# A change to a kernel

A Trainium2 kernel in raw Bass. Each change is traced through the code before it is run; then its result is given, and at the end why.

## The inputs

The reference program's inputs, by name, type and shape:

~~~text
L0_attn_x: float32 [8, 512, 128]
L0_attn_wq: float32 [128, 128]
L0_attn_bq: float32 [128]
L0_attn_wk: float32 [128, 128]
L0_attn_bk: float32 [128]
L0_attn_wv: float32 [128, 128]
L0_attn_bv: float32 [128]
L0_attn_wp: float32 [128, 128]
L0_attn_bp: float32 [128]
L0_ffn_weight: float32 [128, 128]
L0_ffn_bias: float32 [128]
~~~

## The kernel

This version passes the check below. Parts that the changes do not touch are left out, as marked.

~~~python
from contextlib import ExitStack
import numpy as np
import concourse.bass as bass
from concourse import mybir
F32 = mybir.dt.float32
F32R = mybir.dt.float32r
BF16 = mybir.dt.bfloat16
U32 = mybir.dt.uint32
ALU = mybir.AluOpType
ACT = mybir.ActivationFunctionType
X = mybir.AxisListType.X
P = 128
BLOCK = 32
# ... lines 14 to 16 left out
N_HEAD = 16
# ... lines 18 to 21 left out
def build_layer(nc, x, xT_in, proj_wT, ffn_w, bias_cols, bias_rows, tables, out):
    B, T, C = x.shape
    H, D = N_HEAD, C // N_HEAD
    NT = T // P
    NP = H // 2
    NG = H // 4
    SLOTS = 10
    NB = C // BLOCK
    VW = 32
# ... lines 31 to 33 left out
    with ExitStack() as ctx:
# ... lines 35 to 38 left out
        def sem(name):
            return ctx.enter_context(nc.semaphore(name))
# ... lines 41 to 60 left out
        ks = [sb(f"ks{i}", [P, NP, 2, T], F32R) for i in range(2)]
# ... lines 62 to 64 left out
        prob = [sb(f"prob{i}", [P, SLOTS, T]) for i in range(2)]
# ... lines 66 to 68 left out
        backT = sb("backT", [P, T])
# ... lines 70 to 73 left out
        rstd = sb("rstd", [P, 2, NT])
        nmr = sb("nmr", [P, 2, NT])
        x1 = sb("x1", [P, NT, P])
# ... lines 77 to 79 left out
        mxs = sb("mxs", [P, NT * NB])
        mxi = sb("mxi", [P, NT * NB])
        xq = sb("xq", [P, NT * NB, BLOCK])
        mag = sb("mag", [P, 2, NT * NB, BLOCK])
        rnd = sb("rnd", [P, 2, NT * NB, BLOCK])
        x2 = sb("x2", [P, NT, P])
# ... lines 86 to 91 left out
        ones_in = [sem(f"ones_in{i}") for i in range(2)]
# ... lines 93 to 101 left out
        ones_set = sem("ones_set")
# ... lines 103 to 125 left out
        nmr1_done = sem("nmr1_done")
        x1_done = sem("x1_done")
        amax_done = sem("amax_done")
        mxs_done = sem("mxs_done")
        mxi_done = sem("mxi_done")
        xq_done = sem("xq_done")
# ... lines 132 to 138 stand in the diff
        x1b_done = sem("x1b_done")
        st2_done = sem("st2_done")
        mv2_done = sem("mv2_done")
        vpe2_done = sem("vpe2_done")
        rstd2_done = sem("rstd2_done")
        nmr2_done = sem("nmr2_done")
        x2_done = sem("x2_done")
# ... lines 146 to 148 left out
        EXP_SCALE = float(np.float32(1.0 / np.sqrt(D)))
        N_FIRST, N_CONST = 4, 3
        PARTS_OUT = (16 * 3, 16 * 2)
        Q_STACKED, K_STACKED = 16 * 6, 16 * 4
        MISC = [((0, 1), "linear"), ((0, 3), "max"), ((0, 5), "q"), ((0, 7), "v"), ((0, 9), "y"),
# ... lines 154 to 169 stand in the diff
        FIRST_LOOPED, END_LOOPED = 2, B - 3
        def is_at(b, *ns):
            return isinstance(b, int) and b in ns
        def has_front(b):
            return not is_at(b, B - 2, B - 1)
        def misc_order(b):
# ... lines 176 to 182 stand in the diff
                if first and (what in BACK or what == "y" and g == 0):
                    if what == "y_back":
                        order.append(((g, k), "weights"))
                    continue
                order.append(((g, k), what))
            return order
        def place(what, g=None):
            return [at for at, w in MISC if w == what and g in (None, at[0])][0]
        class Use:
# ... lines 192 to 195 left out
            def filled(self, eng):
                eng.wait_ge(self.full, self.before + 1)
            def emptied(self, eng):
                eng.wait_ge(self.free, self.before + 1)
            def take(self, eng):
                if not (isinstance(self.before, int) and self.before == 0):
                    eng.wait_ge(self.free, self.before)
        BEFORE = {what: Use(i, (0, 0)) for i, what in enumerate(["q0", "k0", "v", "q1", "k1", "max"])}
        def uses_before(b):
            counts = [len(BEFORE)] + [len(misc_order(a)) for a in range(b)]
            return [sum((n + 1 - bank) // 2 for n in counts) for bank in range(2)]
        def misc_use(b, what, g=None):
            at = [place_at for place_at, _ in misc_order(b)].index(place(what, g))
            if isinstance(b, int):
                return Use(at, uses_before(b))
# ... lines 211 to 217 stand in the diff
            return max_ps[m % 3], m - before
        def head(g, c):
            return 2 * g + c // 2, c % 2
        def at_hand(eng, count):
# ... lines 222 to 224 left out
            eng.reg_mov(reg, count)
            return eng.snap(reg)
# ... lines 227 to 230 left out
        def send_max_rows(sp, b, g, use, par):
            use.emptied(sp)
            for s in range(2):
                sp.dma_start(qs[par][64 * s + 32:64 * s + 33, 2 * g:2 * g + 2, :].bitcast(F32),
                             maxrow[8 * s:8 * s + 8, g % 2, :].bitcast(F32)).then_inc(maxrow_in, 16)
        def load_residual(sp, b):
            if not (is_at(b, 0)):
                sp.wait_ge(mv1_done, b)
            sp.dma_start(x_res[:, :, :], x_tiles[b]).then_inc(res_loaded, 16)
        def write_parts(sp, f, which):
            dram = (q_dram, k_dram)[which]
            ready = at_hand(sp, 2 * f + 1 + which)
            if not is_at(f, 0):
                sp.wait_ge((q_stacked, k_stacked)[which], (Q_STACKED, K_STACKED)[which] * f)
            sp.wait_ge(lo_done, ready)
            for part, src in enumerate((part_hi[:, which, :].bitcast(F32), rot_b[:, which, :],
                                        part_hi[:, which, :].bitcast(F32))[:3 - which]):
                sp.dma_start(dram[part].rearrange("d h t -> (d h) t"), src).then_inc(parts_out[which], 16)
        def stack(sp, f, par, which):
            dram = (q_dram, k_dram)[which]
            arrived = at_hand(sp, PARTS_OUT[which] * (f + 1))
            if is_at(f, 0, 1):
                sp.wait_ge(cleared_stacks, 3 * (f + 1))
            elif which == 0:
                sp.wait_ge(exp_full, NG * SLOTS * (f - 1))
            sp.wait_ge(parts_out[which], arrived)
            for s in range(2):
                for r in range(2):
                    rows = slice(64 * s + 16 * r, 64 * s + 16 * r + 16)
                    part = r if which == 0 else 0
                    src = dram[part:part + 2, :, NP * s:NP * s + NP, :].rearrange("r d p t -> (r d) p t")
                    if which == 0:
                        sp.dma_start(qs[par][rows, :, :].bitcast(F32), src).then_inc(q_stacked, 16)
                    else:
                        sp.dma_start(ks[par][rows, :, s, :].bitcast(F32), src).then_inc(k_stacked, 16)
                if which == 0:
                    m = 64 * s + 32
# ... lines 268 to 278 stand in the diff
        @block.sync
        def _(sp):
            count_regs[0] = sp.alloc_register("count_at_hand")
            sp.dma_start(xT[0][:, :], xT_in[0]).then_inc(first_in, 16)
            sp.dma_start(wT[:, :, :], proj_wT).then_inc(first_in, 16)
            sp.dma_start(tab[:, 0:2 * T], tables[:, 0:2 * T]).then_inc(const_in, 16)
            sp.dma_start(xT[1][:, :], xT_in[1]).then_inc(x_loaded, 16)
            write_parts(sp, 0, 0)
            stack(sp, 0, 0, 0)
# ... lines 288 to 295 stand in the diff
                if not is_at(b, B - 1):
                    stack(sp, b + 1, 1 - par, 0)
                send_max_rows(sp, b, 1, misc_use(b, "max", 0), par)
                if not is_at(b, 0):
                    load_residual(sp, b - 1)
                if not is_at(b, B - 1):
                    stack(sp, b + 1, 1 - par, 1)
                send_max_rows(sp, b, 2, misc_use(b, "max", 1), par)
                if has_front(b):
                    write_parts(sp, b + 2, 0)
                if not is_at(b, 0, 1):
                    store(sp, b - 2)
                send_max_rows(sp, b, 3, misc_use(b, "max", 2), par)
                if has_front(b):
                    write_parts(sp, b + 2, 1)
                if not is_at(b, B - 1):
                    send_max_rows(sp, b + 1, 0, misc_use(b, "max", 3), 1 - par)
            body(0, 0)
            body(1, 1)
            with sp.Fori(FIRST_LOOPED, END_LOOPED, 2) as i:
                body(i, 0)
                body(i + 1, 1)
            body(B - 2, 0)
# ... lines 319 to 324 stand in the diff
            eng.wait_ge(sine_done, 2 * f + 1 + which)
            eng.tensor_tensor(rot_a[:, which, :], rot_a[:, which, :], rot_b[:, which, :], ALU.add)\
                .then_inc(rotated, 1)
        def split_lo(eng, f, which):
# ... lines 329 to 334 stand in the diff
                use.take(pe)
                for i in range(NT):
                    last = nc.tensor.transpose(use.ps[:, i * P:(i + 1) * P], src(i), ident)
                last.then_inc(use.full, 1)
            def project_front(f, use, w, par):
                if not is_at(f, 0):
# ... lines 341 to 344 left out
            def token_rows(use, source, weights):
                use.take(pe)
                for i in range(NT):
                    last = nc.tensor.matmul(use.ps[:, i * P:(i + 1) * P], source[:, i * P:(i + 1) * P],
                                            weights, start=True, stop=True)
                last.then_inc(use.full, 1)
            def score_unit(b, g, u, par):
                n = SLOTS * NG * b + SLOTS * g + u
                bank, ago = max_bank(g, u)
                if u == 0 and g == 0 and is_at(b, 1):
                    pe.wait_ge(ones_in[1], 16 * 2)
# ... lines 356 to 378 left out
            def softmax_bank(b, g, k, par):
                n = NG * SLOTS * b + SLOTS * g + k
                if k == 0:
                    pe.wait_ge(maxrow_in, 32 * (NG * b + g + 1))
# ... lines 383 to 390 left out
                for c, j, at in parts:
                    p, s = head(g, c)
                    last = nc.tensor.matmul(exp_ps[k % 2][:, at:at + T - j * P],
                                            ks[par][:, p, s, j * P:(j + 1) * P],
                                            qs[par][:, p, j * P:T], start=True, stop=True)
                last.then_inc(exp_full, 1)
            def value_part(b, g, j, par):
# ... lines 398 to 401 left out
                for c in range(4):
# ... lines 403 to 410 left out
                    last = nc.tensor.matmul(val_ps[32 * c:32 * c + VW, j * P:T],
                                            val[par][:, j, 4 * g + c, :], pr, start=j == 0, stop=j == 2,
                                            skip_group_check=True)
                if j == 2:
                    last.then_inc(val_full, 1)
            def turn_max(b, g, use):
                pe.wait_ge(max_done, SLOTS * (NG * b + g + 1))
# ... lines 418 to 420 left out
            def turn_y(b, g, use):
                pe.wait_ge(y_copied, NG * b + g + 1)
# ... lines 423 to 429 left out
            def turn_xd(b, use):
                pe.wait_ge(xd_done, b + 1)
                transposes(use, lambda i: rnd[:, 1, NB * i:NB * (i + 1), :].rearrange("p n c -> p (n c)"))
            def linear(use, turned):
                turned.emptied(pe)
                token_rows(use, backT, fwT[:, :])
# ... lines 436 to 447 left out
            pe.wait_ge(ones_in[0], 16 * 2)
# ... lines 449 to 453 left out
            def body(b, par):
                first = is_at(b, 0)
                order = dict(misc_order(b))
                for g in range(NG):
                    for k in range(SLOTS):
# ... lines 459 to 463 left out
                        if k in (0, 2, 4, 6) and not (first and g == 0):
                            j = (0, 1, 3, 2)[k // 2]
                            if g == 0:
                                value_part(b - 1, NG - 1, j, 1 - par)
                            else:
                                value_part(b, g - 1, j, par)
                        what = order.get((g, k))
                        if what == "max":
                            turn_max(*((b, g + 1) if g < NG - 1 else (b + 1, 0)), misc_use(b, what, g))
                        if what == "y":
                            turn_y(*((b, g - 1) if g > 0 else (b - 1, NG - 1)), misc_use(b, what, g))
                        if what == "v":
                            token_rows(misc_use(b, "v"), xT[1 - par], wT[:, WV, :])
                        if what in ("q", "k"):
                            project_front(b + 2, misc_use(b, what), WQ if what == "q" else WK, par)
                        if what == "weights":
                            turn_weights(misc_use(b, "y_back"))
                        if what == "y_back":
                            turn_y_back(misc_use(b, "y_back"), misc_use(b, "y", 0))
                        if what == "project":
                            project_out(misc_use(b, "project"), misc_use(b, "y_back"))
                        if what == "xd":
                            turn_xd(b - 1, misc_use(b, "xd"))
                        if what == "linear":
                            linear(misc_use(b, "linear"), misc_use(b - 1, "xd"))
            body(0, 0)
            body(1, 1)
            with pe.Fori(FIRST_LOOPED, END_LOOPED, 2) as i:
                body(i, 0)
# ... lines 493 to 502 stand in the diff
            linear(TAIL["linear"], TAIL["xd"])
        @block.scalar
        def _(act):
            def copy_misc(use, dst, width=T):
                use.filled(act)
                nc.scalar.activation(dst, use.ps[:, 0:width], ACT.Copy).then_inc(use.free, 1)
            def swap(f, use, which):
                use.filled(act)
                if not is_at(f, 0):
                    act.wait_ge(parts_out[which], PARTS_OUT[which] * f)
                for to, at in ((0, 64), (64, 0)):
                    last = nc.scalar.activation(rot_b[to:to + 64, which, :], use.ps[at:at + 64, :], ACT.Copy)
                last.then_inc(swapped, 1)
# ... lines 516 to 518 left out
            def max_rows(b, g, use):
                n = NG * b + g
                use.filled(act)
                if not (is_at(b, 0) and g == 0):
                    act.wait_ge(maxrow_in, 32 * n)
                nc.scalar.activation(maxrow[:, g % 2, :], use.ps[0:16, 0:P], ACT.Copy).then_inc(use.free, 1)
            def exponentials(b, g, k):
                n = NG * SLOTS * b + SLOTS * g + k
                act.wait_ge(exp_full, n + 1)
                if k == 0 and not (is_at(b, 0) and g < 2):
                    act.wait_ge(val_full, NG * b + g - 1)
                nc.scalar.activation(prob[g % 2][:, k, :], exp_ps[k % 2][:, :], ACT.Exp,
                                     scale=EXP_SCALE).then_inc(exp_done, 1)
            def copy_y(b, g):
# ... lines 533 to 544 stand in the diff
            act.dma_start(brow[:, :, :], bias_rows).then_inc(const_in, 16)
            act.dma_start(fw[:, :, :], ffn_w.rearrange("o (n c) -> o n c", c=BLOCK)).then_inc(const_in, 16)
            swap(0, BEFORE["q0"], 0)
            swap(0, BEFORE["k0"], 1)
# ... lines 549 to 556 stand in the diff
            max_rows(0, 0, BEFORE["max"])
            def body(b, par):
                order = dict(misc_order(b))
                for g in range(NG):
                    for k in range(SLOTS):
                        exponentials(b, g, k)
                        if order.get((g, k)) == "max":
                            if g < NG - 1:
                                max_rows(b, g + 1, misc_use(b, "max", g))
                            else:
                                max_rows(b + 1, 0, misc_use(b, "max", g))
                        if k == 7 and not (is_at(b, 0) and g == 0):
                            copy_y(*((b, g - 1) if g > 0 else (b - 1, NG - 1)))
                        if has_front(b):
                            if (g, k) == ACT_AT["q_swap"]:
                                swap(b + 2, misc_use(b, "q"), 0)
                            if (g, k) == ACT_AT["k_swap"]:
                                swap(b + 2, misc_use(b, "k"), 1)
                            if (g, k) == ACT_AT["q_hi"]:
                                split_hi(b + 2, 0)
                            if (g, k) == ACT_AT["k_hi"]:
                                split_hi(b + 2, 1)
                        if is_at(b, 0):
                            if (g, k) == ACT_AT["y_back"]:
                                copy_misc(misc_use(b, "y_back"), fwT[:, :], P)
                        else:
# ... lines 583 to 593 stand in the diff
                body(i, 0)
                body(i + 1, 1)
# ... lines 596 to 609 stand in the diff
            ready_reg = dve.alloc_register("stats_ready")
            def rotate_cos(f, use, which):
                dve.wait_ge(swapped, 2 * f + 1 + which)
                w = 2 * which
                V.scalar_tensor_tensor(rot_a[:, which, :], use.ps[:, :], bcol[:, w:w + 1], cos,
                                       ALU.add, ALU.mult).then_inc(use.free, 1)
            def rotate_sin(f, which):
                dve.wait_ge(swapped, 2 * f + 1 + which)
                w = 2 * which + 1
                V.scalar_tensor_tensor(rot_b[:, which, :], rot_b[:, which, :], bcol[:, w:w + 1], sin,
                                       ALU.add, ALU.mult).then_inc(sine_done, 1)
            def set_values(f, use, par):
# ... lines 622 to 624 left out
                else:
                    dve.wait_ge(val_full, NG * (f - 1))
                bias = brow[:, 0, :].rearrange("p (a h d) -> p a h d", a=1, d=D).broadcast_to([P, NT, H, D])
                V.tensor_tensor(val[par][:, :, :, 0:D],
                                use.ps[:, :].rearrange("p (i h d) -> p i h d", i=NT, d=D), bias,
                                ALU.add).then_inc(use.free, 1)
            def row_maxima(b, g, u):
                dve.wait_ge(max_full, SLOTS * NG * b + SLOTS * g + u + 1)
                bank, _ = max_bank(g, u)
                nm = negmax[:, g % 2, :, :, :]
                def reduce(to, scores):
                    return V.tensor_reduce(to, scores, X, ALU.max, negate=True)
# ... lines 637 to 646 left out
            def norm_y(b, g, use):
                use.filled(dve)
                src = use.ps[:, :].rearrange("p (i c w) -> p i c w", i=NT, w=VW)
                V.reciprocal(rden[:, :, :], src[:, :, :, D]).then_inc(rden_set, 1)
                dve.wait_ge(rden_set, NG * b + g + 1)
                r = rden[:, :, :].rearrange("p i (c a) -> p i c a", a=1).broadcast_to([P, NT, 4, D])
                V.tensor_tensor(y_tok[:, :, 4 * g:4 * g + 4, :], src[:, :, :, 0:D], r, ALU.mult)\
                    .then_inc(use.free, 1)
            def add_residual(b, use, h, other, other_ready):
                use.filled(dve)
                dve.wait_ge(other_ready, b + 1)
                if h is x2:
                    dve.wait_ge(stored, 16 * b + 1)
                V.tensor_tensor(h[:, :, :], use.ps[:, :].rearrange("p (i c) -> p i c", i=NT), other[:, :, :],
                                ALU.add).then_inc(use.free, 1)
            def row_stats(b, use, which, h, st_done):
                use.emptied(dve)
                for i in range(NT):
                    last = V.bn_stats(stats[:, which, i, :], h[:, i, :])
                last.then_inc(st_done, 1)
            def moments(b, which, st_done, mv_done):
                ready = b + 1
                if not isinstance(b, int):
                    dve.reg_mov(ready_reg, ready)
                    ready = dve.snap(ready_reg)
                dve.wait_ge(first_in, 16 * N_FIRST)
                dve.wait_ge(st_done, ready)
                for i in range(NT):
                    last = V.bn_aggr(mv[:, which, i, :], stats[:, which, i, :])
                last.then_inc(mv_done, 1)
            def shift(b, which, rstd_done, done):
# ... lines 678 to 683 stand in the diff
                                ALU.max, apply_absolute_value=True).then_inc(amax_done, 1)
                dve.wait_ge(amax_done, b + 1)
                V.tensor_scalar(mxs[:, :], amax[:, :], 1.0 / FP6_MAX, SCALE_FLOOR, ALU.mult, ALU.max)\
                    .then_inc(mxs_done, 1)
                dve.wait_ge(mxs_done, b + 1)
                V.reciprocal(mxi[:, :], mxs[:, :]).then_inc(mxi_done, 1)
            def binades(b):
                dve.wait_ge(xq_done, b + 1)
                V.tensor_scalar(mag[:, 1, :, :].bitcast(U32), xq[:, :, :].bitcast(U32), EXPONENT_BITS, None,
                                ALU.bitwise_and).then_inc(expo_done, 1)
            def magic(b):
                dve.wait_ge(expo_done, b + 1)
                V.tensor_scalar(mag[:, 0, :, :], mag[:, 1, :, :], 1.0, MAGIC, ALU.max, ALU.mult)
                V.tensor_scalar(mag[:, 1, :, :], mag[:, 1, :, :], 1.0, MAGIC_ODD, ALU.max, ALU.mult)\
                    .then_inc(mag_done, 1)
            def lower(b):
                dve.wait_ge(rnd_done, b + 1)
                V.tensor_tensor(rnd[:, 0, :, :], rnd[:, 0, :, :], rnd[:, 1, :, :], ALU.min)\
                    .then_inc(min_done, 1)
            def quantize_weights():
                amx, scl, inv = fw_s[:, 0, :], fw_s[:, 1, :], fw_s[:, 2, :]
                a, m, r, o = (fw_t[:, i, :, :] for i in range(4))
                def spread(v):
                    return v.rearrange("p (n a) -> p n a", a=1).broadcast_to([P, NB, BLOCK])
                def step(n, ins):
                    ins.then_inc(fw_step, 1)
                    dve.wait_ge(fw_step, n)
                step(1, V.tensor_reduce(amx, fw[:, :, :], X, ALU.max, apply_absolute_value=True))
                step(2, V.tensor_scalar(scl, amx, 1.0 / FP6_MAX, SCALE_FLOOR, ALU.mult, ALU.max))
                step(3, V.reciprocal(inv, scl))
                step(4, V.tensor_tensor(a, fw[:, :, :], spread(inv), ALU.mult))
                step(5, V.tensor_scalar(m.bitcast(U32), a.bitcast(U32), EXPONENT_BITS, None, ALU.bitwise_and))
                step(6, V.tensor_scalar(m, m, 1.0, None, ALU.max))
                step(7, V.scalar_tensor_tensor(r, m, MAGIC, a, ALU.mult, ALU.add))
                step(8, V.scalar_tensor_tensor(r, m, -MAGIC, r, ALU.mult, ALU.add))
                step(9, V.scalar_tensor_tensor(o, m, MAGIC_ODD, a, ALU.mult, ALU.add))
                step(10, V.scalar_tensor_tensor(o, m, -MAGIC_ODD, o, ALU.mult, ALU.add))
                step(11, V.tensor_tensor(o, o, r, ALU.min))
                step(12, V.tensor_tensor(o, o, spread(scl), ALU.mult))
            V.memset(ks[0][:, :, 0, :].bitcast(F32), 0.0).then_inc(cleared_stacks, 1)
            dve.wait_ge(first_in, 16 * N_FIRST)
            dve.wait_ge(const_in, 16 * N_CONST)
            for which, use in enumerate((BEFORE["q0"], BEFORE["k0"])):
                rotate_cos(0, use, which)
                rotate_sin(0, which)
                rotate_sum(dve, 0, which)
# ... lines 730 to 739 stand in the diff
                row_maxima(0, 1, u)
            def body(b, par):
                first, last = is_at(b, 0), is_at(b, B - 1)
                order = dict(misc_order(b))
                for g in range(NG):
                    for k in range(SLOTS):
                        if g < 2:
                            row_maxima(b, g + 2, k)
                        elif not last:
# ... lines 749 to 754 stand in the diff
                                if (g, k) == DVE_AT[name + "_cos"]:
                                    rotate_cos(b + 2, misc_use(b, name), which)
                                if (g, k) == DVE_AT[name + "_sin"]:
                                    rotate_sin(b + 2, which)
                        if what == "v":
                            set_values(b + 1, misc_use(b, "v"), 1 - par)
                        if what == "project":
                            add_residual(b - 1, misc_use(b, "project"), x1, x_res, xb_done)
                        if what == "linear":
                            add_residual(b - 2, misc_use(b, "linear"), x2, x1_bias, x1b_done)
                        if not first:
                            if (g, k) == DVE_AT["stats1"]:
                                row_stats(b - 1, misc_use(b, "project"), 0, x1, st1_done)
                            if (g, k) == DVE_AT["moments1"]:
                                moments(b - 1, 0, st1_done, mv1_done)
                            if (g, k) == DVE_AT["shift1"]:
                                shift(b - 1, 0, rstd1_done, nmr1_done)
# ... lines 772 to 775 left out
                            if (g, k) == DVE_AT["magic"]:
                                magic(b - 1)
                            if (g, k) == DVE_AT["lower"]:
                                lower(b - 1)
                        if not is_at(b, 0, 1):
                            if (g, k) == DVE_AT["stats2"]:
                                row_stats(b - 2, misc_use(b, "linear"), 1, x2, st2_done)
                            if (g, k) == DVE_AT["moments2"]:
                                moments(b - 2, 1, st2_done, mv2_done)
                            if (g, k) == DVE_AT["shift2"]:
                                shift(b - 2, 1, rstd2_done, nmr2_done)
            body(0, 0)
            body(1, 1)
            with dve.Fori(FIRST_LOOPED, END_LOOPED, 2) as i:
                body(i, 0)
# ... lines 791 to 813 stand in the diff
            ready_reg = gp.alloc_register("mask_ready")
            def mask(b, g, m):
                n = NG * SLOTS * b + SLOTS * g
                ready = n + 2 * m + 2
                if not isinstance(n, int):
                    gp.reg_mov(ready_reg, ready)
                    ready = gp.snap(ready_reg)
                gp.wait_ge(masks_cast, 3)
                gp.wait_ge(exp_done, ready)
                pr = prob[g % 2]
# ... lines 824 to 830 left out
                G.affine_select(out=at, in_=at, compare_op=ALU.is_ge, fill=0.0, base=0, pattern=pattern,
                                channel_multiplier=-1).then_inc(masked, 1)
            def bias_residual(b):
                gp.wait_ge(res_loaded, 16 * (b + 1))
                if not (is_at(b, 0)):
                    gp.wait_ge(mv1_done, b)
                bias = brow[:, 1, :].rearrange("p (a c) -> p a c", a=1).broadcast_to([P, NT, P])
                G.tensor_tensor(x_res[:, :, :], x_res[:, :, :], bias, ALU.add).then_inc(xb_done, 1)
            def deviation(b, which, ready, mid, done):
                gp.wait_ge(ready, b + 1)
# ... lines 841 to 851 stand in the diff
                    gp.wait_ge(mv2_done, b)
                bias = brow[:, 2, :].rearrange("p (a c) -> p a c", a=1).broadcast_to([P, NT, P])
                G.tensor_tensor(x1_bias[:, :, :], x1[:, :, :], bias, ALU.add).then_inc(x1b_done, 1)
            def round_add(b, odd):
# ... lines 856 to 868 stand in the diff
            G.memset(eps4[:, :], LN_EPS).then_inc(constants_set, 1)
            G.memset(half4[:, :], -0.5).then_inc(stored, 1)
            for v in val:
                last = G.memset(v[:, :, :, D:VW], 1.0)
            last.then_inc(constants_set, 1)
            gp.wait_ge(first_in, 16 * N_FIRST)
            G.tensor_copy(ident_bf[:, :], ident).then_inc(masks_cast, 1)
            for w in range(2):
                G.tensor_copy(causal_bf[:, w, :], causal).then_inc(masks_cast, 1)
            rotate_sum(gp, 1, 0)
            rotate_sum(gp, 1, 1)
            split_lo(gp, 1, 0)
            split_lo(gp, 1, 1)
            for h in range(2):
                G.memset(ks[1][:, :, h, :].bitcast(F32), 0.0).then_inc(cleared_stacks, 1)
            G.memset(qs[1][:, :, :].bitcast(F32), 0.0).then_inc(cleared_stacks, 1)
            def body(b, par):
                for g in range(NG):
                    for k in range(SLOTS):
                        if k % 2 == 1:
                            mask(b, g, k // 2)
                        if has_front(b):
                            if (g, k) == POOL_AT["q_sum"]:
                                rotate_sum(gp, b + 2, 0)
                            if (g, k) == POOL_AT["k_sum"]:
                                rotate_sum(gp, b + 2, 1)
                            if (g, k) == POOL_AT["q_lo"]:
                                split_lo(gp, b + 2, 0)
                            if (g, k) == POOL_AT["k_lo"]:
                                split_lo(gp, b + 2, 1)
                        if not is_at(b, 0):
                            if (g, k) == POOL_AT["bias1"]:
                                bias_residual(b - 1)
# ... lines 902 to 908 stand in the diff
                                round_add(b - 1, 1)
                            if (g, k) == POOL_AT["sub_even"]:
                                round_sub(b - 1, 0)
# ... lines 912 to 918 stand in the diff
                            deviation(b - 2, 1, mv2_done, vpe2_done, rstd2_done)
            body(0, 0)
            body(1, 1)
            with gp.Fori(FIRST_LOOPED, END_LOOPED, 2) as i:
                body(i, 0)
# ... lines 924 to 938 stand in the diff
    D = C // N_HEAD
    half = D // 2
    i = np.arange(half, dtype=np.float32)
    theta = (np.float32(1.0) / np.power(np.float32(10000.0), np.float32(2.0) * i / np.float32(D))).astype(np.float32)
# ... lines 943 to 945 left out
    d2, odd = p % (C // 2) // N_HEAD, p // (C // 2)
    cos = c[:, d2].T
    sin = s[:, d2].T * np.where(odd == 0, -1.0, 1.0).astype(np.float32)[:, None]
# ... lines 949 to 951 left out
def kernel(L0_attn_x, L0_attn_wq, L0_attn_bq, L0_attn_wk, L0_attn_bk, L0_attn_wv, L0_attn_bv, L0_attn_wp,
# ... lines 953 to 956 left out
    B, T, C = x.shape
    D = C // N_HEAD
# ... lines 959 to 978 left out
~~~

## The check

Each version is built for the chip and then run in the instruction-level simulator with its race detector on. The run must end, and the outputs must be finite and agree with the reference within bounds. A version can fail by a data race, a semaphore race, a deadlock, NaN or inf, wrong values, a read of memory that it has not written, or a refusal by the build. The simulator fills memory that was never written with NaN and refuses most reads of bytes that still belong to an earlier tile.

## Change 1, to the kernel above

~~~diff
--- before.py
+++ after.py
@@ -132,7 +132,7 @@
         expo_done = sem("expo_done")
         mag_done = sem("mag_done")
         add_done = sem("add_done")
-        even_done = sem("even_done")
+        tail_step = sem("tail_step")
         rnd_done = sem("rnd_done")
         min_done = sem("min_done")
         xd_done = sem("xd_done")
@@ -154,16 +154,16 @@
                 ((1, 1), "y_back"), ((1, 3), "max"), ((1, 5), "project"), ((1, 7), "k"), ((1, 9), "y"),
                 ((2, 3), "max"), ((2, 9), "y"),
                 ((3, 3), "max"), ((3, 8), "xd"), ((3, 9), "y")]
-        ACT_AT = {"q_swap": (0, 5), "k_swap": (1, 7), "y_back": (1, 1), "q_hi": (1, 4), "k_hi": (2, 5),
+        ACT_AT = {"q_swap": (0, 5), "k_swap": (1, 7), "y_back": (1, 1), "q_hi": (1, 4), "k_hi": (2, 4),
                   "xd": (3, 8), "norm1": [(2, 0), (2, 1), (2, 2), (2, 3)],
                   "norm2": [(0, 8), (0, 9), (1, 0), (1, 2)]}
         DVE_AT = {"stats2": (0, 3), "moments2": (0, 4), "q_cos": (0, 6), "q_sin": (0, 7),
                   "shift2": (0, 8), "stats1": (1, 6), "moments1": (1, 7), "k_cos": (1, 8),
                   "k_sin": (2, 1), "shift1": (2, 0), "block_scales": (2, 4), "binades": (2, 6),
-                  "magic": (2, 8), "lower": (3, 3)}
+                  "magic": (2, 7), "lower": (3, 3)}
         POOL_AT = {"deviation2": (0, 6), "q_sum": (1, 0), "bias1": (1, 2), "q_lo": (1, 6),
-                   "deviation1": (1, 8), "k_sum": (2, 2), "over_scales": (2, 4), "k_lo": (2, 6),
-                   "add_even": (2, 8), "add_odd": (2, 9), "sub_even": (3, 0), "sub_odd": (3, 2),
+                   "deviation1": (1, 8), "k_sum": (2, 2), "over_scales": (2, 4), "k_lo": (2, 4),
+                   "add_even": (2, 7), "add_odd": (2, 8), "sub_even": (2, 9), "sub_odd": (3, 1),
                    "dequantize": (3, 4), "bias2": (3, 6)}
         FRONT = ["q", "k"]
         BACK = ["y_back", "project", "xd", "linear"]
@@ -176,7 +176,7 @@
             first, last = is_at(b, 0), is_at(b, B - 1)
             order = []
             for (g, k), what in MISC:
-                if what in FRONT and not has_front(b) or last and (what == "v" or what == "max" and g == NG - 1):
+                if what in FRONT and not has_front(b) or last and (what in ("v", "xd") or what == "max" and g == NG - 1):
                     continue
                 if what == "linear" and is_at(b, 1):
                     continue
@@ -211,7 +211,7 @@
             looped = uses_before(FIRST_LOOPED)
             return Use(at, [looped[bank] + (b - FIRST_LOOPED) * ((len(MISC) + 1 - bank) // 2) for bank in range(2)])
         TAIL = {what: Use(i, uses_before(B))
-                for i, what in enumerate(["linear_before", "y", "y_back", "project", "xd", "linear"])}
+                for i, what in enumerate(["xd_before", "y", "linear_before", "y_back", "project", "xd", "linear"])}
         def max_bank(g, u):
             m = SLOTS * (g % 2) + u
             before = [j for j in range(m - 2 * SLOTS, m) if (j % (2 * SLOTS)) % 3 == m % 3][-1]
@@ -268,11 +268,15 @@
                     sp.dma_start(qs[par][m:m + 1, :, :].bitcast(F32),
                                  ks[par][m + 8:m + 9, :, s, :].bitcast(F32)).then_inc(q_stacked, 16)
         def stack_ones(sp, par):
-            sp.wait_ge(ones_set, 1)
             sp.wait_ge(cleared_stacks, 3 * (par + 1))
+            if par == 0:
+                sp.wait_ge(ones_set, 1)
+            else:
+                sp.wait_ge(ones_in[0], 32)
             for s in range(2):
                 m = 64 * s + 32
-                sp.dma_start(ks[par][m:m + 1, :, s, :].bitcast(F32), prob[0][0:NP, 0, :]).then_inc(ones_in[par], 16)
+                src = prob[0][0:NP, 0, :] if par == 0 else ks[0][m:m + 1, :, s, :].bitcast(F32)
+                sp.dma_start(ks[par][m:m + 1, :, s, :].bitcast(F32), src).then_inc(ones_in[par], 16)
         def store(sp, b):
             sp.wait_ge(x2_done, b + 1)
             sp.dma_start(out_tiles[b], x2[:, :, :]).then_inc(stored, 16)
@@ -288,8 +292,8 @@
             stack_ones(sp, 0)
             write_parts(sp, 1, 0)
             write_parts(sp, 1, 1)
+            send_max_rows(sp, 0, 0, BEFORE["max"], 0)
             stack_ones(sp, 1)
-            send_max_rows(sp, 0, 0, BEFORE["max"], 0)
             def body(b, par):
                 if has_front(b):
                     load_x(sp, b + 2, par, BEFORE["v"] if is_at(b, 0) else misc_use(b - 1, "v"))
@@ -319,6 +323,7 @@
             body(B - 1, 1)
             load_residual(sp, B - 1)
             store(sp, B - 2)
+            sp.wait_ge(tail_step, 4)
             store(sp, B - 1)
             sp.wait_ge(stored, 16 * B + 1)
         def rotate_sum(eng, f, which):
@@ -329,6 +334,15 @@
             eng.wait_ge(hi_done, 2 * f + 1 + which)
             eng.tensor_tensor(rot_b[:, which, :], rot_a[:, which, :], part_hi[:, which, :].bitcast(F32),
                               ALU.subtract).then_inc(lo_done, 1)
+        def over_scales(eng, b):
+            eng.wait_ge(mxi_done, b + 1)
+            inv = mxi[:, :].rearrange("p (n a) -> p n a", a=1).broadcast_to([P, NT * NB, BLOCK])
+            eng.tensor_tensor(xq[:, :, :], x1[:, :, :].rearrange("p i (n c) -> p (i n) c", c=BLOCK), inv,
+                            ALU.mult).then_inc(xq_done, 1)
+        def dequantize(eng, b):
+            eng.wait_ge(min_done, b + 1)
+            s = mxs[:, :].rearrange("p (n a) -> p n a", a=1).broadcast_to([P, NT * NB, BLOCK])
+            eng.tensor_tensor(rnd[:, 1, :, :], rnd[:, 0, :, :], s, ALU.mult).then_inc(xd_done, 1)
         @block.tensor
         def _(pe):
             def transposes(use, src):
@@ -493,10 +507,11 @@
                 body(i + 1, 1)
             body(B - 2, 0)
             body(B - 1, 1)
-            linear(TAIL["linear_before"], misc_use(B - 1, "xd"))
             for j in (0, 1, 3, 2):
                 value_part(B - 1, NG - 1, j, 1)
+            turn_xd(B - 2, TAIL["xd_before"])
             turn_y(B - 1, NG - 1, TAIL["y"])
+            linear(TAIL["linear_before"], TAIL["xd_before"])
             turn_y_back(TAIL["y_back"], TAIL["y"])
             project_out(TAIL["project"], TAIL["y_back"])
             turn_xd(B - 1, TAIL["xd"])
@@ -533,12 +548,12 @@
                 n = NG * b + g
                 act.wait_ge(val_full, n + 1)
                 nc.scalar.activation(y_raw[:, g % 2, :], val_ps[:, :], ACT.Copy).then_inc(y_copied, 1)
-            def norm(b, which, h, i, ready, done):
-                if i == 0:
-                    act.wait_ge(ready, b + 1)
-                one = nc.scalar.activation(h[:, i, :], h[:, i, :], ACT.Identity,
-                                           bias=nmr[:, which, i:i + 1], scale=rstd[:, which, i:i + 1])
-                if i == NT - 1:
+            def norm(b, which, h, tiles, ready, done, last=True):
+                act.wait_ge(ready, b + 1)
+                for i in tiles:
+                    one = nc.scalar.activation(h[:, i, :], h[:, i, :], ACT.Identity,
+                                               bias=nmr[:, which, i:i + 1], scale=rstd[:, which, i:i + 1])
+                if last:
                     one.then_inc(done, 1)
             act.dma_start(tab[:, 2 * T:], tables[:, 2 * T:]).then_inc(first_in, 16)
             act.dma_start(bcol[:, :], bias_cols).then_inc(first_in, 16)
@@ -549,8 +564,8 @@
             split_hi(0, 0)
             split_hi(0, 1)
             write_parts(act, 0, 1)
+            swap(1, BEFORE["q1"], 0)
             stack(act, 0, 0, 1)
-            swap(1, BEFORE["q1"], 0)
             swap(1, BEFORE["k1"], 1)
             split_hi(1, 0)
             split_hi(1, 1)
@@ -583,11 +598,13 @@
                             if (g, k) == ACT_AT["y_back"]:
                                 copy_misc(misc_use(b, "y_back"), backT[:, :])
                             if (g, k) in ACT_AT["norm1"]:
-                                norm(b - 1, 0, x1, ACT_AT["norm1"].index((g, k)), nmr1_done, x1_done)
-                            if (g, k) == ACT_AT["xd"]:
+                                i = ACT_AT["norm1"].index((g, k))
+                                norm(b - 1, 0, x1, [i], nmr1_done, x1_done, i == NT - 1)
+                            if (g, k) == ACT_AT["xd"] and not is_at(b, B - 1):
                                 copy_misc(misc_use(b, "xd"), backT[:, :])
                         if not is_at(b, 0, 1) and (g, k) in ACT_AT["norm2"]:
-                            norm(b - 2, 1, x2, ACT_AT["norm2"].index((g, k)), nmr2_done, x2_done)
+                            i = ACT_AT["norm2"].index((g, k))
+                            norm(b - 2, 1, x2, [i], nmr2_done, x2_done, i == NT - 1)
             body(0, 0)
             body(1, 1)
             with act.Fori(FIRST_LOOPED, END_LOOPED, 2) as i:
@@ -596,14 +613,12 @@
             body(B - 2, 0)
             body(B - 1, 1)
             copy_y(B - 1, NG - 1)
-            for i in range(NT):
-                norm(B - 2, 1, x2, i, nmr2_done, x2_done)
+            copy_misc(TAIL["xd_before"], backT[:, :])
             copy_misc(TAIL["y_back"], backT[:, :])
-            for i in range(NT):
-                norm(B - 1, 0, x1, i, nmr1_done, x1_done)
+            norm(B - 1, 0, x1, (0, 1), nmr1_done, x1_done)
+            norm(B - 2, 1, x2, range(NT), nmr2_done, x2_done)
             copy_misc(TAIL["xd"], backT[:, :])
-            for i in range(NT):
-                norm(B - 1, 1, x2, i, nmr2_done, x2_done)
+            norm(B - 1, 1, x2, (0, 1), nmr2_done, x2_done)
         @block.vector
         def _(dve):
             V = nc.vector
@@ -678,6 +693,11 @@
                 dve.wait_ge(rstd_done, b + 1)
                 V.scalar_tensor_tensor(nmr[:, which, :], mv[:, which, :, 0], -1.0, rstd[:, which, :],
                                        ALU.mult, ALU.mult).then_inc(done, 1)
+            def norm_rest(which, h):
+                for i in (2, 3):
+                    last = V.tensor_scalar(h[:, i, :], h[:, i, :], rstd[:, which, i:i + 1],
+                                           nmr[:, which, i:i + 1], ALU.mult, ALU.add)
+                last.then_inc(tail_step, 1)
             def block_scales(b):
                 dve.wait_ge(x1_done, b + 1)
                 V.tensor_reduce(amax[:, :], x1[:, :, :].rearrange("p i (n c) -> p (i n) c", c=BLOCK), X,
@@ -730,10 +750,10 @@
             split_lo(dve, 0, 0)
             split_lo(dve, 0, 1)
             set_values(0, BEFORE["v"], 0)
+            quantize_weights()
             for which, use in enumerate((BEFORE["q1"], BEFORE["k1"])):
                 rotate_cos(1, use, which)
                 rotate_sin(1, which)
-            quantize_weights()
             for u in range(SLOTS):
                 row_maxima(0, 0, u)
             for u in range(SLOTS):
@@ -749,6 +769,8 @@
                             row_maxima(b + 1, g - 2, k)
                         what = order.get((g, k))
                         if what == "y":
+                            if last and g > 0:
+                                misc_use(b, "y", g - 1).emptied(dve)
                             norm_y(*((b, g - 1) if g > 0 else (b - 1, NG - 1)), misc_use(b, "y", g))
                         if has_front(b):
                             for which, name in enumerate("qk"):
@@ -791,23 +813,36 @@
                 body(i + 1, 1)
             body(B - 2, 0)
             body(B - 1, 1)
+            misc_use(B - 1, "y", NG - 1).emptied(dve)
+            norm_y(B - 1, NG - 1, TAIL["y"])
             add_residual(B - 2, TAIL["linear_before"], x2, x1_bias, x1b_done)
-            row_stats(B - 2, TAIL["linear_before"], 1, x2, st2_done)
-            moments(B - 2, 1, st2_done, mv2_done)
-            shift(B - 2, 1, rstd2_done, nmr2_done)
-            norm_y(B - 1, NG - 1, TAIL["y"])
             add_residual(B - 1, TAIL["project"], x1, x_res, xb_done)
             row_stats(B - 1, TAIL["project"], 0, x1, st1_done)
             moments(B - 1, 0, st1_done, mv1_done)
+            row_stats(B - 2, TAIL["linear_before"], 1, x2, st2_done)
+            moments(B - 2, 1, st2_done, mv2_done)
             shift(B - 1, 0, rstd1_done, nmr1_done)
+            dve.wait_ge(nmr1_done, B)
+            norm_rest(0, x1)
+            shift(B - 2, 1, rstd2_done, nmr2_done)
+            dve.wait_ge(tail_step, 1)
             block_scales(B - 1)
+            over_scales(dve, B - 1)
             binades(B - 1)
             magic(B - 1)
+            dve.wait_ge(mag_done, B)
+            V.tensor_tensor(rnd[:, 0, :, :], xq[:, :, :], mag[:, 0, :, :], ALU.add).then_inc(tail_step, 1)
+            dve.wait_ge(tail_step, 2)
+            V.tensor_tensor(rnd[:, 0, :, :], rnd[:, 0, :, :], mag[:, 0, :, :], ALU.subtract).then_inc(tail_step, 1)
+            dve.wait_ge(tail_step, 3)
             lower(B - 1)
+            dequantize(dve, B - 1)
             add_residual(B - 1, TAIL["linear"], x2, x1_bias, x1b_done)
             row_stats(B - 1, TAIL["linear"], 1, x2, st2_done)
             moments(B - 1, 1, st2_done, mv2_done)
             shift(B - 1, 1, rstd2_done, nmr2_done)
+            dve.wait_ge(nmr2_done, B)
+            norm_rest(1, x2)
         @block.gpsimd
         def _(gp):
             G = nc.gpsimd
@@ -841,11 +876,6 @@
                 G.tensor_tensor(vpe[:, which, :], mv[:, which, :, 1], eps4[:, :], ALU.add).then_inc(mid, 1)
                 gp.wait_ge(mid, b + 1)
                 G.tensor_tensor(rstd[:, which, :], vpe[:, which, :], half4[:, :], ALU.pow).then_inc(done, 1)
-            def over_scales(b):
-                gp.wait_ge(mxi_done, b + 1)
-                inv = mxi[:, :].rearrange("p (n a) -> p n a", a=1).broadcast_to([P, NT * NB, BLOCK])
-                G.tensor_tensor(xq[:, :, :], x1[:, :, :].rearrange("p i (n c) -> p (i n) c", c=BLOCK), inv,
-                                ALU.mult).then_inc(xq_done, 1)
             def bias_x1(b):
                 gp.wait_ge(x1_done, b + 1)
                 if not (is_at(b, 0)):
@@ -856,13 +886,10 @@
                 gp.wait_ge(mag_done, b + 1)
                 G.tensor_tensor(rnd[:, odd, :, :], xq[:, :, :], mag[:, odd, :, :], ALU.add).then_inc(add_done, 1)
             def round_sub(b, odd):
-                gp.wait_ge(add_done, 2 * b + 1 + odd)
-                G.tensor_tensor(rnd[:, odd, :, :], rnd[:, odd, :, :], mag[:, odd, :, :], ALU.subtract)\
-                    .then_inc(rnd_done if odd else even_done, 1)
-            def dequantize(b):
-                gp.wait_ge(min_done, b + 1)
-                s = mxs[:, :].rearrange("p (n a) -> p n a", a=1).broadcast_to([P, NT * NB, BLOCK])
-                G.tensor_tensor(rnd[:, 1, :, :], rnd[:, 0, :, :], s, ALU.mult).then_inc(xd_done, 1)
+                gp.wait_ge(add_done, 2 * b + 1 + (odd if not is_at(b, B - 1) else 0))
+                less = G.tensor_tensor(rnd[:, odd, :, :], rnd[:, odd, :, :], mag[:, odd, :, :], ALU.subtract)
+                if odd:
+                    less.then_inc(rnd_done, 1)
             G.memset(qs[0][:, :, :].bitcast(F32), 0.0).then_inc(cleared_stacks, 1)
             G.memset(ks[0][:, :, 1, :].bitcast(F32), 0.0).then_inc(cleared_stacks, 1)
             G.memset(prob[0][0:NP, 0, :], 1.0).then_inc(ones_set, 1)
@@ -902,7 +929,7 @@
                             if (g, k) == POOL_AT["deviation1"]:
                                 deviation(b - 1, 0, mv1_done, vpe1_done, rstd1_done)
                             if (g, k) == POOL_AT["over_scales"]:
-                                over_scales(b - 1)
+                                over_scales(gp, b - 1)
                             if (g, k) == POOL_AT["add_even"]:
                                 round_add(b - 1, 0)
                             if (g, k) == POOL_AT["add_odd"]:
@@ -912,7 +939,7 @@
                             if (g, k) == POOL_AT["sub_odd"]:
                                 round_sub(b - 1, 1)
                             if (g, k) == POOL_AT["dequantize"]:
-                                dequantize(b - 1)
+                                dequantize(gp, b - 1)
                             if (g, k) == POOL_AT["bias2"]:
                                 bias_x1(b - 1)
                         if not is_at(b, 0, 1) and (g, k) == POOL_AT["deviation2"]:
@@ -924,15 +951,11 @@
                 body(i + 1, 1)
             body(B - 2, 0)
             body(B - 1, 1)
-            deviation(B - 2, 1, mv2_done, vpe2_done, rstd2_done)
             bias_residual(B - 1)
             deviation(B - 1, 0, mv1_done, vpe1_done, rstd1_done)
-            over_scales(B - 1)
-            round_add(B - 1, 0)
+            deviation(B - 2, 1, mv2_done, vpe2_done, rstd2_done)
             round_add(B - 1, 1)
-            round_sub(B - 1, 0)
             round_sub(B - 1, 1)
-            dequantize(B - 1)
             bias_x1(B - 1)
             deviation(B - 1, 1, mv2_done, vpe2_done, rstd2_done)
 def constants(T, C):
~~~

### Trace

1. Hunks in order.
- `even_done` goes, `tail_step` comes.
- Slots move: `k_hi` (2,4), `magic` (2,7), `k_lo` (2,4), adds (2,7)/(2,8), subs (2,9)/(3,1).
- The last block drops "xd" from `misc_order`; TAIL gets seven uses.
- `stack_ones(1)` copies from `ks[0]` and follows the first `send_max_rows`.
- SP waits `tail_step` 4 before the last store.
- `over_scales` and `dequantize` take an engine.
- PE tail: `turn_xd(B - 2)` and `linear` move.
- `norm` takes a tile list; the ACT prologue puts `swap(1, q1)` before `stack`; the ACT tail is reordered.
- DVE gets `norm_rest`, an earlier `quantize_weights`, extra `emptied` waits and most of the last rounding; Pool loses that work.

2. Can `stack_ones(1)` read `ks[0]` rows 32 and 96 before they hold ones? It waits `ones_in[0]` 32, and the two DMAs of `stack_ones(0)` give 16 each, so both have landed. Later stacks write rows `64 * s + 16 * r` for 16 rows, that is 0–31 and 64–95, never 32 or 96. The destination clear is covered by `cleared_stacks` 6 (DVE 1, Pool 2, then Pool 3). Source and destination are both [1, 8, T] as F32. PE's `ones_in[1], 16 * 2` still guards block 1.

3. Does moving it behind `send_max_rows(0, 0)` block? That call needs `BEFORE["max"]` emptied, which needs block 0 scores; these wait `ones_in[0]`, not `ones_in[1]`. No cycle.

4. ACT prologue: `swap(1, q1, 0)` needs q1 filled and `parts_out[0]` 48. The 48 comes from SP's `write_parts(sp, 0, 0)`, which is fed by DVE's first `split_lo`. q1 is use 3, on bank 1 behind k0, freed by `rotate_cos(0, k0)`. None of these needs `k_stacked`. PE's prologue projections are left out; the printed lines show no cycle. `quantize_weights` uses `fw` buffers and `fw_step`, and its `const_in` wait already stands earlier, so its move only delays DVE.

5. Looped slots. At (2,4) Pool runs `split_lo` first, waiting `hi_done` from ACT's (2,4), which waits for `k_sum` at Pool (2,2). Then `over_scales` waits `mxi_done`, from DVE (2,4), whose `x1_done` comes from ACT (2,3). DVE (2,6) waits `xq_done`; Pool (2,7) waits `mag_done` of DVE (2,7); DVE (3,3) waits `rnd_done` of Pool (3,1). Every wait points to an equal or earlier slot, and ACT waits on no later rounding.

6. Does losing `even_done` remove an order? `lower` waited only on `rnd_done`, before and after. Even subtract precedes odd subtract on Pool, the two touch different halves of `rnd` and `mag`, and `rnd_done` on the later, odd one covers the even one. In-loop `add_done` waits 2b+1 and 2b+2. In the tail Pool has made 2(B-1) increments plus one, and `round_sub(B-1, 1)` waits 2(B-1)+1+0. The constant agrees.

7. Bank counts. The last order is linear, max, y, y_back, max, project, y, max, y, y: ten uses, five per bank. TAIL indices: xd_before 0, y 1, linear_before 2, y_back 3, project 4, xd 5, linear 6. Bank 0 runs y(2,9), xd_before, linear_before, project, linear, freed by DVE, ACT, DVE, DVE, DVE. Bank 1 runs y(3,9), y, y_back, xd. PE takes them in that order, and DVE does `norm_y` before both residuals. ACT skips "xd" at B-1, so no lookup misses. The new `emptied` waits name uses DVE itself freed earlier.

8. `backT`: the xd_before copy is read by `linear`. Can the y_back copy overwrite it? `copy_misc(TAIL["y_back"])` waits on `turn_y_back`, issued on PE after those matmuls, and the skill's TensorE page says matmuls complete in program order. The closing event is `use.filled(act)`.

9. `rnd[:, 1]` is now read by `turn_xd(B - 2)` in the tail, while Pool's `round_add(B-1, 1)` writes it. Pool waits `mag_done` B; DVE reaches `magic` only after `add_residual(B - 2)` saw `linear_before` full, which PE issues after that transpose. That same chain includes `xd_done` B-1, so Pool's old reads of `rnd[:, 0]` and `mxs` are over before DVE writes them. Old Pool reads of `xq` and `mag` ended before the `rnd_done` that DVE met in `lower(B - 2)`.

10. Split norms. ACT writes x1 tiles 0 and 1, DVE tiles 2 and 3. DVE waits `nmr1_done` B; `shift` already waited `rstd1_done` B. `block_scales` waits `x1_done` B and `tail_step` 1. Does Pool's `bias_x1(B - 1)`, which waits only `x1_done`, see tiles 2 and 3? Pool has first passed `gp.wait_ge(mag_done, b + 1)`, signalled after `dve.wait_ge(tail_step, 1)`. It is ordered transitively. Pointer scalars are two fp32 [P, 1] columns, legal for DVE, and mult then add equals the ACT affine.

11. DVE rounding: add waits `mag_done` B, subtract waits `tail_step` 2, `lower` follows `tail_step` 3 and waits `rnd_done` B. `dequantize` waits `min_done` and overwrites `rnd[:, 1]` after `min` read it. `xq_done` and `xd_done` get their last increment from DVE, later than every Pool increment by the chain in step 9, so no wait can be met early.

12. Statistics: Pool order deviation(B-1, 0), then deviation(B-2, 1); DVE order moments 0, moments 1, shift 0, shift 1. They match. `rstd[:, 1]` is rewritten for B-1 only after x2 of B-2 was stored, since `add_residual` waits `stored` 16(B-1)+1, and that store waits ACT's `x2_done` B-1.

13. Last store: `tail_step` reaches 1, 2, 3, 4, all from DVE; SP waits 4 after `store(B - 2)`, then `x2_done` B for ACT's half. Both halves are covered, and SP's wait does not hold back the earlier store.

14. Weighing: no fault is found. The riskiest new access is `bias_x1` reading tiles written by DVE; `gp.wait_ge(mag_done, b + 1)` closes it. The remaining doubt is PE's left-out prologue and the detector's handling of transitive order. The forecast is a pass.

Verdict before the run: it passes the check (chance of passing: 86 in 100).

### Result

The version passed the check.

## Why change 1 passed

A near version failed with a data race:

~~~text
RaceCondition: Single-core race (core 0)
READ(mag) without proper synchronization with prior op WRITE(mag) which is DVE instruction #776, but this READ is only synchronized with DVE instructions through #775.
Prior Instruction I-5756 : DVE TensorScalarPtr wait:S[expo_done]>=8 out=[dt.float32@mag_set:[[1024, 128], [1, 512]]] in=[dt.float32@mag_set+512:[[1024, 128], [1, 512]], 1, 1572864] op0=AluOpType.max reverse0=False op1=AluOpType.mult reverse1=False apply_transpose=False is_tensor_scalar_addr=False is_scalar_tensor_tensor=False is_tensor_tensor_scan=False negate_second_output=False 
[cut]
~~~

From that version to this one:

~~~diff
--- before.py
+++ after.py
@@ -831,4 +831,5 @@
             binades(B - 1)
             magic(B - 1)
+            dve.wait_ge(mag_done, B)
             V.tensor_tensor(rnd[:, 0, :, :], xq[:, :, :], mag[:, 0, :, :], ALU.add).then_inc(tail_step, 1)
             dve.wait_ge(tail_step, 2)
~~~

The easiest place to break is DVE's new tail read of `mag[:, 0, :, :]`. `magic` issues two `tensor_scalar` instructions. The first writes `mag[:, 0, :, :]` and increments nothing. The second writes `mag[:, 1, :, :]` and carries `.then_inc(mag_done, 1)`. The rounding add follows on the same engine, and `dve.wait_ge(mag_done, B)` is its only wait that covers the first write.

The near version differs only by lacking that line. Its message names DVE instruction #776, an op with max then mult, output at offset 0 of `mag_set`, input at +512 and `wait:S[expo_done]>=8`. That is the first instruction of `magic` for the last block, with B = 8. The unsynchronized READ is not printed; likely it is the rounding add. "Only synchronized ... through #775" fits the `expo_done` wait, so #775 is likely the instruction of `binades`.

The deciding rule comes from the message: DVE program order does not count as synchronization for a read after a write. The Trainium skill's VectorE page also says DRAIN does not make such a read safe, but it lists one intervening DVE op as removing the stale read it measured, and the second `tensor_scalar` stands between. Whether the near version reads stale data on a chip is not run.

The trace in hindsight. The forecast was right. Step 11 decided it: "add waits `mag_done` B" is the line whose absence failed, though the step does not spell out the hazard, and step 14 ranks `bias_x1` as riskiest instead.

Step 10 is false in "which waits only `x1_done`": `bias_x1` also has `gp.wait_ge(mv2_done, b)`, here 7. That count comes from `moments(B - 2, ...)`, before `norm_rest(0, x1)`, so it does not cover tiles 2 and 3; the closing chain through `mag_done` stands.

Recounted and right: `cleared_stacks` 6, ten uses in the last order, `add_done` 2(B-1)+1, `tail_step` 4.

Steps 4 and 5 lean partly on left-out PE and `split_hi` lines. The pass settles, for the checker, the doubts about PE's prologue and transitive order.

To carry over. When work moves from Pool onto DVE beside its producer, check that each read of a just-written buffer has an explicit drain or a wait that covers the write, directly or transitively: for instance one on an increment made by that write or by a later compute instruction of the same engine, as `mag_done` on the second instruction of `magic` covers the first.
